# A change to a kernel

A Trainium2 kernel in raw Bass. Each change is traced through the code before it is run; then its result is given, and at the end why.

## The kernel

This version passes the check below. Parts that the changes do not touch are left out, as marked.

~~~python
from contextlib import ExitStack
import concourse.bass as bass
from concourse import mybir
F32 = mybir.dt.float32
BF16 = mybir.dt.bfloat16
U32 = mybir.dt.uint32
ALU = mybir.AluOpType
ACT = mybir.ActivationFunctionType
AX = mybir.AxisListType
ENGINE = mybir.EngineType
EVERY_ENGINE = [ENGINE.PE, ENGINE.Activation, ENGINE.Pool, ENGINE.DVE, ENGINE.SP]
P = 128
CT = 4
CW = CT * P
# ... lines 15 to 18 left out
class Core:
# ... lines 20 to 26 left out
        self.bank = [ctx.enter_context(nc.psum_tensor(f"bank{i}", [P, 512], F32)) for i in range(8)]
# ... lines 28 to 49 left out
    def sb(self, name, shape, dt=F32, ctx=None):
        return (ctx or self.ctx).enter_context(self.nc.sbuf_tensor(name, shape, dt))
    def sem(self, name):
        handle = self.nc.alloc_semaphore(name=name)
        self.part_sems.append(handle)
        return handle
# ... lines 56 to 62 left out
    def norm_vector(self, L, c):
# ... lines 64 to 77 left out
        for i in range(CT):
            last = v.tensor_scalar(self.xn[:, i, :], tile(i), self.meanvar[:, i, 0:1], self.rstd[:, i:i + 1],
                                   ALU.subtract, ALU.mult)
        last.then_inc(self.ln_xn, 1)
    def norm_pool(self, L):
        self.nc.gpsimd.wait_ge(self.ln_ve, L + 1)
        self.nc.gpsimd.tensor_tensor(self.rstd[:], self.veps[:], self.mhalf[:, 0:CT], ALU.pow)\
            .then_inc(self.ln_rs, 1)
    def norm_tensor(self, L):
        pe = self.nc.tensor
        pe.wait_ge(self.ln_xn, L + 1)
        if not isinstance(L, int) or L > 0:
            pe.wait_ge(self.ln_ev, L)
        for i in range(CT):
            last = pe.transpose(self.bank[7][:, i * P:(i + 1) * P], self.xn[:, i, :], self.ident[:])
        last.then_inc(self.ln_tr, 1)
    def norm_scalar(self, L, dst):
        self.nc.scalar.wait_ge(self.ln_tr, L + 1)
        self.nc.scalar.activation(dst, self.bank[7][:], ACT.Copy).then_inc(self.ln_ev, 1)
def constants(k):
    nc = k.nc
    loaded, zeroed, made = k.sem("x_loaded"), k.sem("const_zeroed"), k.sem("const_made")
    with nc.Block() as block:
        @block.sync
        def _(sp):
            sp.dma_start(k.X[:], k.t["x"].rearrange("(t p) d -> p t d", p=P)).then_inc(loaded, 16)
            sp.wait_ge(loaded, 16)
        @block.gpsimd
        def _(pool):
            nc.gpsimd.memset(k.ident[:], 0.0)
            nc.gpsimd.memset(k.ones[:], 1.0)
            nc.gpsimd.memset(k.mhalf[:], -0.5).then_inc(zeroed, 1)
            pool.wait_ge(zeroed, 1)
            nc.gpsimd.affine_select(out=k.ident[:], in_=k.ident[:], compare_op=ALU.not_equal, fill=1.0, base=0,
                                    pattern=[[-1, P]], channel_multiplier=1).then_inc(made, 1)
        @block.vector
        def _(dve):
            dve.wait_ge(made, 1)
            nc.vector.tensor_copy(k.identb[:], k.ident[:])
def mamba(k):
    nc, t, N, C = k.nc, k.t, k.N, k.C
    DI = t["in_proj_w"].shape[1] // 2
    H = DI // P
    NS = t["A_log"].shape[1]
    R = t["dt_proj_w"].shape[0]
    FB = t["ffn_w1"].shape[1] // P
    KC = t["conv_w"].shape[1]
    PAD = KC - 1
    L0 = k.L
    bank = k.bank
    tmp = ExitStack()
    sb = lambda name, shape, dt=F32: k.sb(name, shape, dt, tmp)
    with tmp:
        inw = sb("inw", [P, 2 * DI])
        g1 = sb("g1", [P, 1])
        b1 = sb("b1", [P, 1])
        g2 = sb("g2", [P, 1])
        b2 = sb("b2", [P, 1])
        cw = sb("cw", [P, H, KC])
        cb = sb("cb", [P, H])
        xpw = sb("xpw", [P, H, R + 2 * NS])
        xpw3 = sb("xpw3", [P, H, 3, 2 * NS])
        dtw = sb("dtw", [R, DI])
        dtb = sb("dtb", [P, H])
        A = sb("A", [P, H, NS])
        Dp = sb("Dp", [P, H])
        outw = sb("outw", [P, H, P])
        w1 = sb("m_w1", [P, FB * P])
        w1b = sb("m_w1b", [P, FB])
        w2 = sb("m_w2", [P, FB, P])
        w2b = sb("m_w2b", [1, P])
        xo = sb("xo", [P, k.T, P])
        xi = sb("xi", [P, H, PAD + N])
        sz = sb("sz", [P, H, N])
        xc = sb("xc", [P, H, N])
        dt = sb("dt", [P, H, N])
        dtx = sb("dtx", [P, H, N])
        BC3 = sb("BC3", [96, N], BF16)
        sel = sb("sel", [96, 2 * NS, P], BF16)
        rt1 = sb("rt1", [96, CW])
        rt2 = sb("rt2", [96, CW])
        hib = sb("hib", [96, CW], BF16)
        midb = sb("midb", [96, CW], BF16)
        lr = sb("lr", [R, CW])
        dBx = sb("dBx", [P, 2, H, CW])
# ... lines 163 to 168 stand in the diff
        s_r2 = k.sem("m_r2")
        s_ve2 = k.sem("m_ve2")
        s_xo = k.sem("m_xo")
        s_un = k.sem("m_un")
        s_in = k.sem("m_in")
        s_inev = k.sem("m_inev")
        s_cv = k.sem("m_conv")
        s_xc = k.sem("m_xc")
        s_xd = k.sem("m_xd")
        s_xde = k.sem("m_xde")
        s_bc = k.sem("m_bc")
        s_dtm = k.sem("m_dtm")
        s_dta = k.sem("m_dta")
        s_sp = k.sem("m_softplus")
        s_dt = k.sem("m_dt")
        s_dtx = k.sem("m_dtx")
        s_A = k.sem("m_A")
        wloads = [
            (inw[:], t["in_proj_w"]), (g1[:], t["ln1_g"].rearrange("(p o) -> p o", o=1)),
            (b1[:], t["ln1_b"].rearrange("(p o) -> p o", o=1)), (g2[:], t["ln2_g"].rearrange("(p o) -> p o", o=1)),
            (b2[:], t["ln2_b"].rearrange("(p o) -> p o", o=1)),
            (cw[:], t["conv_w"].rearrange("(h p) k -> p h k", p=P)),
            (cb[:], t["conv_b"].rearrange("(h p) -> p h", p=P)),
            (xpw[:], t["x_proj_w"].rearrange("(h p) k -> p h k", p=P)),
            (dtw[:], t["dt_proj_w"]), (dtb[:], t["dt_proj_b"].rearrange("(h p) -> p h", p=P)),
            (A[:], t["A_log"].rearrange("(h p) n -> p h n", p=P)), (Dp[:], t["D"].rearrange("(h p) -> p h", p=P)),
            (outw[:], t["out_proj_w"].rearrange("(h p) d -> p h d", p=P)),
            (w1[:], t["ffn_w1"]), (w1b[:], t["ffn_b1"].rearrange("(f p) -> p f", p=P)),
            (w2[:], t["ffn_w2"].rearrange("(f p) d -> p f d", p=P)),
            (w2b[:], t["ffn_b2"].rearrange("(o d) -> o d", o=1)),
        ]
        with nc.Block() as block:
            @block.sync
            def _(sp):
                with nc.allow_non_contiguous_dma(reason="small weights"):
                    for dst, src in wloads:
                        sp.dma_start(dst, src).then_inc(wl, 16)
            @block.gpsimd
            def _(pool):
                nc.gpsimd.memset(sel[:], 0.0)
                nc.gpsimd.memset(state[:], 0.0)
                nc.gpsimd.memset(xi[:, :, 0:PAD], 0.0).then_inc(sel0, 1)
                pool.wait_ge(sel0, 1)
                for part in range(3):
                    last = nc.gpsimd.affine_select(out=sel[:], in_=sel[:], compare_op=ALU.not_equal, fill=1.0,
                                                   base=-32 * part, pattern=[[-1, 2 * NS], [0, P]],
                                                   channel_multiplier=1)
                    last.then_inc(selm, 1)
                    pool.wait_ge(selm, part + 1)
                for c in range(C):
                    k.norm_pool(L0 + c)
                    pool.wait_ge(s_ve2, c + 1)
                    nc.gpsimd.tensor_tensor(r2[:], r2[:], k.mhalf[:, 0:CT], ALU.pow).then_inc(s_r2, 1)
            @block.vector
            def _(dve):
                dve.wait_ge(wl, 16 * len(wloads))
                for p in range(3):
                    last = nc.vector.tensor_copy(xpw3[:, :, p, :], xpw[:, :, R:R + 2 * NS])
                last.then_inc(s_A, 1)
                def norm(c):
                    L = L0 + c
                    v = nc.vector
                    tile = lambda i: k.X[:, c * CT + i, :]
                    for i in range(CT):
                        last = v.bn_stats(k.stats[:, i, :], tile(i))
                    last.then_inc(k.ln_st, 1)
                    v.wait_ge(k.ln_st, L + 1)
                    for i in range(CT):
                        last = v.bn_aggr(k.meanvar[:, i, :], k.stats[:, i, :])
                    last.then_inc(k.ln_mv, 1)
                    v.wait_ge(k.ln_mv, L + 1)
                    v.tensor_scalar(k.veps[:], k.meanvar[:, :, 1], EPS, None, ALU.add).then_inc(k.ln_ve, 1)
                    v.wait_ge(k.ln_rs, L + 1)
                    for i in range(CT):
                        last = v.tensor_scalar(xo[:, c * CT + i, :], tile(i), k.meanvar[:, i, 0:1],
                                               k.rstd[:, i:i + 1], ALU.subtract, ALU.mult)
                    last.then_inc(s_xo, 1)
                    v.tensor_tensor(r2[:], k.meanvar[:, :, 1], k.rstd[:], ALU.mult).then_inc(s_un, 1)
                    v.wait_ge(s_un, 3 * c + 1)
                    v.tensor_tensor(r2[:], r2[:], k.rstd[:], ALU.mult).then_inc(s_un, 1)
# ... lines 249 to 254 left out
                    for i in range(CT):
                        last = v.tensor_scalar(k.xn[:, i, :], xo[:, c * CT + i, :], r2[:, i:i + 1], None, ALU.mult)
                    last.then_inc(k.ln_xn, 1)
                    v.nop().then_inc(s_un, 1)
                def conv(c):
                    a = PAD + c * CW
                    for hh in range(H):
                        acc = xc[:, hh, c * CW:(c + 1) * CW]
                        dve.wait_ge(s_inev, 2 * H * c + hh + 1)
                        n0 = KC * (c * H + hh)
                        nc.vector.tensor_scalar(acc, xi[:, hh, a - PAD:a - PAD + CW], cw[:, hh, 0:1],
                                                cb[:, hh:hh + 1], ALU.mult, ALU.add).then_inc(s_cv, 1)
                        for j in range(1, KC):
                            dve.wait_ge(s_cv, n0 + j)
                            nc.vector.scalar_tensor_tensor(
                                out=acc, in0=xi[:, hh, a - PAD + j:a - PAD + j + CW], scalar=cw[:, hh, j:j + 1],
                                in1=acc, op0=ALU.mult, op1=ALU.add).then_inc(s_cv, 1)
# ... lines 272 to 297 left out
                for c in range(C):
                    cs = slice(c * CW, (c + 1) * CW)
                    dve.wait_ge(s_sp, 2)
                    nc.vector.tensor_tensor(dt[:, :, cs], dt[:, :, cs], dtx[:, :, cs], ALU.add).then_inc(s_dt, 1)
                    dve.wait_ge(s_dt, c + 1)
                    nc.vector.tensor_tensor(dtx[:, :, cs], dt[:, :, cs], xc[:, :, cs], ALU.mult)
            @block.tensor
            def _(pe):
                pe.wait_ge(wl, 16 * len(wloads))
                pe.wait_ge(s_A, 1)
                def branches(c):
                    k.norm_tensor(L0 + c)
                    pe.wait_ge(k.ln_ev, L0 + c + 1)
                    if c:
                        pe.wait_ge(s_inev, 2 * H * c)
                    for b in range(2 * H):
                        nc.tensor.matmul(bank[b][:], inw[:, b * P:(b + 1) * P], k.xnT[:, c * CW:(c + 1) * CW],
                                         start=True, stop=True).then_inc(s_in, 1)
                def b_c_rank(c):
                    cs = slice(c * CW, (c + 1) * CW)
                    pe.wait_ge(s_xc, c + 1)
                    if c:
                        pe.wait_ge(s_bc, 8 * c)
                    for hh in range(H):
                        last = nc.tensor.matmul(bank[4][0:96, :], xpw3[:, hh].rearrange("p a b -> p (a b)"),
                                                xc[:, hh, cs], start=(hh == 0), stop=(hh == H - 1))
                    last.then_inc(s_xd, 1)
                    for hh in range(H):
                        last = nc.tensor.matmul(bank[5][0:R, :], xpw[:, hh, 0:R], xc[:, hh, cs],
                                                start=(hh == 0), stop=(hh == H - 1))
                    last.then_inc(s_xd, 1)
                def steps_dt(c):
                    pe.wait_ge(s_bc, 8 * c + 8)
                    for hh in range(H):
                        if hh or c:
                            pe.wait_ge(s_dta, 2 * (c * H + hh))
                        nc.tensor.matmul(bank[6][:], dtw[:, hh * P:(hh + 1) * P], lr[:], start=True, stop=True)\
                            .then_inc(s_dtm, 1)
                branches(0)
                for c in range(C + 1):
                    if c + 1 < C:
                        branches(c + 1)
                    if c:
                        steps_dt(c - 1)
                    if c < C:
                        b_c_rank(c)
            @block.scalar
            def _(act):
                act.wait_ge(wl, 16 * len(wloads))
                act.wait_ge(sel0, 1)
                def take_branches(c):
                    cs = slice(c * CW, (c + 1) * CW)
                    act.wait_ge(k.ln_tr, L0 + c + 1)
                    nc.scalar.activation(k.xnT[:, cs], bank[7][:], ACT.Identity, bias=b1[:], scale=g1[:])\
                        .then_inc(k.ln_ev, 1)
                    for b in range(2 * H):
                        act.wait_ge(s_in, 2 * H * c + b + 1)
                        if b < H:
                            nc.scalar.activation(xi[:, b, PAD + c * CW:PAD + (c + 1) * CW], bank[b][:], ACT.Copy)\
                                .then_inc(s_inev, 1)
                        else:
                            nc.scalar.activation(sz[:, b - H, cs], bank[b][:], ACT.Silu).then_inc(s_inev, 1)
                def take_dt(c):
                    cs = slice(c * CW, (c + 1) * CW)
                    for hh in range(H):
                        act.wait_ge(s_dtm, c * H + hh + 1)
                        nc.scalar.activation(dt[:, hh, cs], bank[6][:], ACT.Relu, bias=dtb[:, hh:hh + 1])\
                            .then_inc(s_dta, 1)
                        nc.scalar.activation(dtx[:, hh, cs], bank[6][:], ACT.Abs, bias=dtb[:, hh:hh + 1])\
                            .then_inc(s_dta, 1)
                take_branches(0)
                for c in range(C + 1):
                    if c + 1 < C:
                        take_branches(c + 1)
                    if c:
                        take_dt(c - 1)
                    if c < C:
                        cs = slice(c * CW, (c + 1) * CW)
                        act.wait_ge(s_cv, KC * H * (c + 1))
                        nc.scalar.activation(xc[:, :, cs], xc[:, :, cs], ACT.Silu).then_inc(s_xc, 1)
                act.wait_ge(s_dta, 2 * H * C)
                nc.scalar.activation(dtx[:], dtx[:], ACT.Exp, scale=-1.0).then_inc(s_sp, 1)
                nc.scalar.activation(A[:], A[:], ACT.Exp).then_inc(s_A, 1)
                act.wait_ge(s_sp, 1)
                nc.scalar.activation(dtx[:], dtx[:], ACT.Ln, bias=1.0).then_inc(s_sp, 1)
                act.wait_ge(s_A, 2)
                nc.scalar.mul(A[:], A[:], -1.0)
        k.L += C
        q_b = k.sem("q_b")
        q_c = k.sem("q_c")
# ... lines 388 to 393 stand in the diff
        q_y = k.sem("q_y")
        q_yc = k.sem("q_yc")
        q_yg = k.sem("q_yg")
        yT = sb("yT", [P, H, CW])
        o_mm = k.sem("o_mm")
        o_x1 = k.sem("o_x1")
        x1 = xo
        assert H == 2
        U = C * NS
        cols = lambda c: slice(c * CW, (c + 1) * CW)
        decay_bank = lambda u, hh: bank[2 * (u % 2) + hh]
        sum_bank = lambda hh: bank[4 + hh]
        b_bank, c_bank = bank[6], bank[7]
        def wait(engine, sem, count):
            if count > 0:
                engine.wait_ge(sem, count)
        with nc.Block() as block:
            @block.tensor
            def _(pe):
# ... lines 413 to 418 stand in the diff
                        wait(pe, o_x1, c)
                    nc.tensor.matmul(c_bank[:], sel[:, NS + n, :], BC3[:, cols(c)], start=True, stop=True)\
                        .then_inc(q_c, 1)
                def y_sum(u):
                    c, n = divmod(u, NS)
                    if n == 0:
                        wait(pe, q_yc, H * c)
                    pe.wait_ge(q_hC, u + 1)
                    for hh in range(H):
                        last = nc.tensor.matmul(sum_bank(hh)[:], k.ident[:], hC[:, u % 2, hh, :],
                                                start=(n == 0), stop=(n == NS - 1))
                    last.then_inc(q_y, 1)
                def project(c):
                    pe.wait_ge(q_yg, c + 1)
                    pe.wait_ge(q_cs, (c + 1) * NS)
                    for i in range(CT):
                        for hh in range(H):
                            last = nc.tensor.matmul(c_bank[:, i * P:(i + 1) * P], yT[:, hh, i * P:(i + 1) * P],
                                                    outw[:, hh, :], start=(hh == 0), stop=(hh == H - 1))
                    last.then_inc(o_mm, 1)
                spread(0)
                for u in range(U):
                    c, n = divmod(u, NS)
                    if n < NS - 1:
                        spread(u + 1)
                    if n:
                        y_sum(u - 1)
                    if n == NS - 1:
                        y_sum(u)
                        project(c)
                        if c + 1 < C:
                            spread(u + 1)
            @block.scalar
            def _(act):
# ... lines 453 to 458 stand in the diff
                    for hh in range(H):
                        nc.scalar.activation(decay_bank(u, hh)[:], dt[:, hh, cols(c)], ACT.Exp,
                                             scale=A[:, hh, n:n + 1]).then_inc(q_dA, 1)
                    if u >= 2:
                        keep_state(u - 2)
# ... lines 464 to 469 stand in the diff
            def _(dve):
                v = nc.vector
                def gated(c):
                    dve.wait_ge(q_y, (c + 1) * NS)
                    for hh in range(H):
                        v.scalar_tensor_tensor(out=yT[:, hh, :], in0=xc[:, hh, cols(c)], scalar=Dp[:, hh:hh + 1],
                                               in1=sum_bank(hh)[:], op0=ALU.mult, op1=ALU.add).then_inc(q_yc, 1)
                    dve.wait_ge(q_yc, H * (c + 1))
                    v.tensor_tensor(yT[:], yT[:], sz[:, :, cols(c)], ALU.mult).then_inc(q_yg, 1)
                def residual(c):
# ... lines 480 to 508 stand in the diff
        f_cp = k.sem("f_cp")
        f_h = k.sem("f_h")
        f_ev = k.sem("f_ev")
        f_y = k.sem("f_y")
        L1 = k.L
        with nc.Block() as block:
            @block.gpsimd
            def _(pool):
                for c in range(C):
                    k.norm_pool(L1 + c)
            @block.vector
            def _(dve):
                for c in range(C):
                    xt = k.X[:, c * CT:(c + 1) * CT, :]
                    nc.vector.tensor_tensor(xt, xt, x1[:, c * CT:(c + 1) * CT, :], ALU.add).then_inc(f_x, 1)
                keep, k.X = k.X, x1
                for c in range(C):
                    k.norm_vector(L1 + c, c)
                k.X = keep
                for c in range(C):
                    dve.wait_ge(f_x, c + 1)
                    dve.wait_ge(f_y, c + 1)
                    xt = k.X[:, c * CT:(c + 1) * CT, :]
                    nc.vector.tensor_tensor(xt, bank[4 + c % 2][:].rearrange("p (i d) -> p i d", i=CT), xt, ALU.add)\
                        .then_inc(f_cp, 1)
            @block.tensor
            def _(pe):
                for c in range(C):
                    k.norm_tensor(L1 + c)
                    pe.wait_ge(k.ln_ev, L1 + c + 1)
                    for f in range(FB):
                        if c:
                            pe.wait_ge(f_ev, (c - 1) * FB + f + 1)
                        nc.tensor.matmul(bank[f][:], w1[:, f * P:(f + 1) * P], k.xnT[:, c * CW:(c + 1) * CW],
                                         start=True, stop=True).then_inc(f_h, 1)
                    if c >= 2:
                        pe.wait_ge(f_cp, c - 1)
                    pe.wait_ge(f_ev, c * FB + FB)
                    for i in range(CT):
                        dst = bank[4 + c % 2][:, i * P:(i + 1) * P]
                        nc.tensor.matmul(dst, k.ones[0:1, :], w2b[:], start=True, stop=False)
                        for f in range(FB):
                            last = nc.tensor.matmul(dst, hT[c % 2][:, f, i * P:(i + 1) * P], w2[:, f, :],
                                                    start=False, stop=(f == FB - 1))
                    last.then_inc(f_y, 1)
            @block.scalar
            def _(act):
                for c in range(C):
                    act.wait_ge(k.ln_tr, L1 + c + 1)
                    nc.scalar.activation(k.xnT[:, c * CW:(c + 1) * CW], bank[7][:], ACT.Identity, bias=b2[:],
                                         scale=g2[:]).then_inc(k.ln_ev, 1)
                    for f in range(FB):
                        act.wait_ge(f_h, c * FB + f + 1)
                        if c >= 2:
                            act.wait_ge(f_y, c - 1)
                        nc.scalar.activation(hT[c % 2][:, f, :], bank[f][:], ACT.Gelu_apprx_tanh,
                                             bias=w1b[:, f:f + 1]).then_inc(f_ev, 1)
        k.L += C
def top_two(k, dve, act_sem, src, top, ti, tf, s):
    nc = k.nc
    for i in range(k.T):
        last = nc.vector.max(top[:, i, :], src[:, i, :])
    last.then_inc(s, 1)
    dve.wait_ge(s, act_sem + 1)
    for i in range(k.T):
        last = nc.vector.max_index(ti[:, i, :], top[:, i, :], src[:, i, :])
    last.then_inc(s, 1)
    dve.wait_ge(s, act_sem + 2)
    nc.vector.tensor_copy(tf[:], ti[:, :, 0:2]).then_inc(s, 1)
def experts(k, name, gated):
    nc, t, C, T, E = k.nc, k.t, k.C, k.T, k.E
    L0, bank, pre = k.L, k.bank, name
    FB = t[pre + "_w1"].shape[2] // P
    tmp = ExitStack()
    sb = lambda n, shape, dt=F32: k.sb(f"{name}_{n}", shape, dt, tmp)
    sem = lambda n: k.sem(f"{name}_{n}")
    with tmp:
        gw = sb("gw", [P, E])
        gb = sb("gb", [1, E])
        lg = sb("lg", [P, T, E])
# ... lines 589 to 610 left out
        with nc.Block() as block:
# ... lines 612 to 640 left out
            def _(dve):
# ... lines 642 to 653 left out
                nc.vector.tensor_tensor(wt[:, 1, :], ex[:], wt[:, 0, :], ALU.mult).then_inc(g_cb, 1)
                dve.wait_ge(g_cb, 5)
                dve.wait_ge(g_top, 3)
                for e in range(E):
                    if e:
                        dve.wait_ge(g_cb, 5 + 2 * e)
                    for j in range(2):
                        last = nc.vector.scalar_tensor_tensor(out=pick[:, j, :], in0=tf[:, :, j], scalar=float(e),
                                                              in1=wt[:, j, :], op0=ALU.is_equal, op1=ALU.mult)
# ... lines 663 to 666 left out
        with nc.Block() as block:
# ... lines 668 to 753 left out
            def _(dve):
# ... lines 755 to 757 left out
                def up(ep, u, c):
                    q = (ep * 2 + u) * C + c
                    for f in range(FB):
# ... lines 761 to 765 left out
                        nc.vector.tensor_tensor(hT[c % 2][:, f, :], bank[2 + f % 2][:], sg[:, f % 2, :], ALU.mult)\
                            .then_inc(s_hev, 1)
                def add(ep, u, c):
# ... lines 769 to 772 left out
                    for i in range(CT):
                        xt = k.X[:, c * CT + i, :]
                        last = nc.vector.scalar_tensor_tensor(
                            out=xt, in0=bank[4 + c % 2][:, i * P:(i + 1) * P],
                            scalar=comb[:, bass.ds(e, 1), c * CT + i], in1=xt, op0=ALU.mult, op1=ALU.add)
# ... lines 778 to 797 left out
def linear(k):
    nc, t, C, T = k.nc, k.t, k.C, k.T
    L0, bank = k.L, k.bank
    EPSA = 1e-6
    tmp = ExitStack()
    sb = lambda n, shape, dt=F32: k.sb("lin_" + n, shape, dt, tmp)
    sem = lambda n: k.sem("lin_" + n)
    with tmp:
# ... lines 806 to 812 left out
        Gn, tl, H, M = (sb(n, [P, P]) for n in ("Gn", "tl", "H", "M"))
# ... lines 814 to 816 left out
        with nc.Block() as block:
# ... lines 818 to 835 left out
            def _(act):
                for c in range(C):
                    k.norm_scalar(L0 + c, k.xnT[:, c * CW:(c + 1) * CW])
                    for i in range(c * CT, (c + 1) * CT):
# ... lines 840 to 842 left out
                        nc.scalar.activation(qk[:, i % 2, :], bank[i % 2][:, 0:2 * P], ACT.Copy).then_inc(s_ev, 1)
# ... lines 844 to 875 left out
            def _(dve):
# ... lines 877 to 885 left out
                v.tensor_scalar(diag[:], k.ident[:], nk[:, 1:2], None, ALU.mult).then_inc(s_row, 1)
# ... lines 887 to 889 left out
                v.scalar_tensor_tensor(out=Gn[:], in0=bank[2][:, 0:P], scalar=nk[:, 0:1], in1=sums[:, P:2 * P],
                                       op0=ALU.mult, op1=ALU.mult).then_inc(s_v, 1)
                dve.wait_ge(s_v, 3)
                v.scalar_tensor_tensor(out=tl[:], in0=sums[:, 0:P], scalar=EPSA, in1=sums[:, P:2 * P],
                                       op0=ALU.mult, op1=ALU.mult).then_inc(s_v, 1)
# ... lines 895 to 901 left out
                v.scalar_tensor_tensor(out=H[:], in0=Gn[:], scalar=1.0, in1=tl[:], op0=ALU.add, op1=ALU.mult)\
                    .then_inc(s_v, 1)
                dve.wait_ge(s_v, 7)
                v.tensor_scalar(H[:], H[:], gam[:], None, ALU.mult).then_inc(s_v, 1)
# ... lines 906 to 928 left out
def deep(k):
    nc, t, C, T, E = k.nc, k.t, k.C, k.T, k.E
    L0, bank = k.L, k.bank
    tmp = ExitStack()
    sb = lambda n, shape, dt=F32: k.sb("deep_" + n, shape, dt, tmp)
    sem = lambda n: k.sem("deep_" + n)
    with tmp:
# ... lines 936 to 952 left out
        with nc.Block() as block:
# ... lines 954 to 999 left out
            def _(dve):
# ... lines 1001 to 1008 left out
                v.tensor_scalar(lg[:], lg[:], sm[:], None, ALU.mult).then_inc(s_sm, 1)
# ... lines 1010 to 1014 left out
                for e in range(E):
                    if e:
                        dve.wait_ge(s_cb, 1 + e)
                    for j in range(2):
                        v.scalar_tensor_tensor(out=pick[:, j, :], in0=tf[:, :, j], scalar=float(e),
                                               in1=top[:, :, j], op0=ALU.is_equal, op1=ALU.mult)
# ... lines 1021 to 1032 left out
        with nc.Block() as block:
# ... lines 1034 to 1118 left out
            def _(dve):
                v = nc.vector
                for e in range(E):
                    for c in range(C):
# ... lines 1123 to 1127 left out
                        v.tensor_tensor(tiles(ry[c % 2]), tiles(bank[4 + c % 2]),
                                        r3[:, e, None, :].to_broadcast([P, CT, P]), ALU.add).then_inc(s_yb, 1)
                        dve.wait_ge(s_yb, q + 1)
                        for i in range(CT):
                            yt = ry[c % 2][:, i * P:(i + 1) * P]
                            last = v.tensor_scalar(yt, yt, 0.0, comb[:, e, c * CT + i:c * CT + i + 1], ALU.max, ALU.mult)
# ... lines 1134 to 1141 left out
def softmax_mixer(k, name, windowed):
    nc, t, C, T = k.nc, k.t, k.C, k.T
    bank = k.bank
# ... lines 1145 to 1154 left out
    sb = lambda n, shape, dt=F32: k.sb(f"{name}_{n}", shape, dt, tmp)
    sem = lambda n: k.sem(f"{name}_{n}")
    with tmp:
# ... lines 1158 to 1209 left out
        with nc.Block() as block:
# ... lines 1211 to 1215 left out
            def _(pool):
# ... lines 1217 to 1244 left out
                if not windowed:
# ... lines 1246 to 1250 left out
                    for i in range(2):
                        wide = lambda a: a[:, :, None].to_broadcast([P, HEADS, 1])
# ... lines 1253 to 1255 left out
            def _(dve):
# ... lines 1257 to 1262 left out
                if not windowed:
                    v.memset(norm2max[:], 0.0)
                    dve.wait_ge(lw, 16 * len(loads))
                    v.tensor_tensor(X0[:], k.X[:], bo[:, None, :].to_broadcast([P, T, P]), ALU.add)
                    v.tensor_scalar(bqkv[:, 0:P], bqkv[:, 0:P], SCALE, None, ALU.mult)
# ... lines 1268 to 1282 left out
            def _(act):
# ... lines 1284 to 1286 left out
                nc.scalar.activation(wqkv[:, 0:P], wqkv[:, 0:P], ACT.Copy, scale=SCALE)
        k.L += C
        def wait(engine, sem, count):
            if count > 0:
                engine.wait_ge(sem, count)
        inside = lambda y: 0 <= y < T
        FIRST = -5
        with nc.Block() as block:
            def qkv(pe, y):
                wait(pe, s_raw, y)
                wait(pe, s_qT, min(y - 1, T))
# ... lines 1298 to 1306 left out
            def turn_q(pe, y):
                wait(pe, s_raw, min(y + 2, T))
                turn(pe, y, qp, 6, s_tq)
            def turn_k(pe, y):
                wait(pe, s_q2, y - 2)
# ... lines 1312 to 1322 left out
            def first_pass(pe, y, g):
# ... lines 1324 to 1326 left out
                wait(pe, s_mx, y * G + (g - 1))
# ... lines 1328 to 1334 left out
            def second_pass(pe, y, g):
                if g == 0:
                    pe.wait_ge(s_q2, y + 1)
                wait(pe, s_ex, y * G + (g - 1))
# ... lines 1339 to 1346 left out
            def values(pe, y, m):
                if m == 0:
                    pe.wait_ge(s_V, y + 1)
                    wait(pe, s_osb, y)
# ... lines 1351 to 1359 left out
            def to_queries(pe, y):
                pe.wait_ge(s_osb, y + 1)
                wait(pe, s_x, y)
# ... lines 1363 to 1398 left out
            def take_raw(act, y):
                act.wait_ge(s_qkv, y + 1)
                wait(act, s_rot, 2 * (y - 2) + 1)
                nc.scalar.activation(raw[:, y % 2, :], bank[6][:, 0:3 * P], ACT.Copy).then_inc(s_raw, 1)
            def high_parts(act, y):
# ... lines 1404 to 1407 left out
                wait(act, s_tq, y - 1)
                wait(act, s_tk, y - 1)
                qk = qk_of(y)
                wide = lambda a: a[:, :, None, :].to_broadcast([P, HEADS, 3, HD])
                nc.scalar.activation(qp[y % 2][:, :, 2:5, :], wide(qk[:, 0]), ACT.Copy)
                nc.scalar.activation(kp[y % 2][:, :, 0:3, :], wide(qk[:, 1]), ACT.Copy).then_inc(s_hi, 1)
            def take_V(act, y):
                act.wait_ge(s_raw, y + 1)
                wait(act, s_pv, 4 * (y - RV + 2))
                nc.scalar.activation(V[:, y % RV, :, 0:HD], heads_of(raw[:, y % 2, 2 * P:3 * P]), ACT.Copy).then_inc(s_V, 1)
            def take_qT(act, y):
                act.wait_ge(s_tq, y + 1)
                wait(act, s_s, G * (y - 2))
                wait(act, s_q2, y - 2)
                nc.scalar.activation(qT[:, y % 3].rearrange("p g q -> p (g q)"), bf16_bank(6), ACT.Copy).then_inc(s_qT, 1)
            def take_kT(act, y, u):
                act.wait_ge(s_tk, y + 1)
                wait(act, s_t, G * (y - R + 2))
                rows = slice(64 * u, 64 * u + 64)
                nc.scalar.activation(kT[rows, y % R, :, u, :], bf16_bank(5)[rows, :].rearrange("p (g q) -> p g q", g=G),
                                     ACT.Copy).then_inc(s_kT, 1)
            def weights(act, y, w):
                n = y * G + w
                wait(act, s_pv, (n - 4) // 2 + 1)
# ... lines 1432 to 1449 left out
            def add_bias(dve, y):
                dve.wait_ge(s_qkv, y + 1)
                wait(dve, s_hi, y - 1)
                wait(dve, s_V, y - 1)
                wait(dve, s_sp, 4 * (y - 2) + 1)
                nc.vector.tensor_tensor(raw[:, y % 2, :], bank[6][:, 0:3 * P], bqkv[:], ALU.add).then_inc(s_raw, 1)
            def maximum(dve, y, g):
                dve.wait_ge(s_s, y * G + (g + 1))
                if g == 0:
                    wait(dve, s_mp, 5 * y)
                nc.vector.tensor_reduce(mx[:, 2 * g:2 * g + 2], bank[g % 2][:, 0:2 * HW].rearrange("p (j q) -> p j q", j=2),
                                        AX.X, ALU.max, negate=True).then_inc(s_mx, 1)
            def lengths(dve, y):
                v = nc.vector
                dve.wait_ge(s_raw, y + 1)
                v.tensor_tensor(square[:], qk_of(y), qk_of(y), ALU.mult).then_inc(s_nm, 1)
# ... lines 1466 to 1469 left out
            def split_maxima(dve, y):
                dve.wait_ge(s_mx, y * G + G)
                wait(dve, s_mt, y)
# ... lines 1473 to 1483 left out
            def maxima_onto_q(dve, y):
                dve.wait_ge(s_mt, y + 1)
                wait(dve, s_t, G * (y - 1))
                flat = lambda a: a.rearrange("p g q -> p (g q)")
                nc.vector.tensor_tensor(flat(q2[:, y % 2]), flat(qT[:, y % 3]), bf16_bank(5), ALU.add).then_inc(s_q2, 1)
            def take_values(dve, y):
                dve.wait_ge(s_pv, 4 * y + 4)
                wait(dve, s_t4, y)
                nc.vector.tensor_copy(osb[:].rearrange("p m q -> p (m q)"), bank[4][:]).then_inc(s_osb, 1)
            def normalise(dve, y):
                dve.wait_ge(s_t4, y + 1)
                wait(dve, s_t1, y)
                cols = bank[7][:].rearrange("p (h e) -> p h e", e=32)
                nc.vector.reciprocal(rec[:], cols[:, :, HD]).then_inc(s_rec, 1)
                dve.wait_ge(s_rec, y + 1)
                nc.vector.tensor_tensor(on[:], cols[:, :, 0:HD], rec[:, :, None].to_broadcast([P, HEADS, HD]), ALU.mult)\
                    .then_inc(s_on, 1)
            def take_features(dve, y):
                dve.wait_ge(s_t1, y + 1)
                wait(dve, s_pr, y)
# ... lines 1504 to 1531 left out
            def rotate(pool, y):
                pool.wait_ge(s_raw, y + 1)
                wait(pool, s_hi, y)
                pairs = raw[:, y % 2, 0:2 * P].rearrange("p (h d e) -> p h d e", d=HD // 2, e=2)
                for n, (x, a) in enumerate(((0, 0), (1, 1), (1, 0), (0, 1))):
                    f = cs[:, y, a, None, :].to_broadcast([P, 2 * HEADS, HD // 2])
                    last = nc.gpsimd.tensor_tensor(rot[:, n], pairs[:, :, :, x], f, ALU.mult)
# ... lines 1539 to 1551 left out
        if not windowed:
# ... lines 1553 to 1556 left out
            with nc.Block() as block:
                @block.vector
                def _(dve):
# ... lines 1560 to 1566 left out
                    v.tensor_tensor(both[:, 2:3], both[:, 0:1], both[:, 1:2], ALU.mult).then_inc(s_f, 1)
# ... lines 1568 to 1587 left out
def split_in_parts(k, pool, y, qk, qp, kp, left, s_sp, first=True):
# ... lines 1589 to 1591 left out
    wide = lambda a, n: a[:, :, None, :].to_broadcast([P, HEADS, n, HD])
# ... lines 1593 to 1608 left out
def all_keys(k, name, b, tmp):
    nc, T, bank = k.nc, k.T, k.bank
# ... lines 1611 to 1613 left out
    sb = lambda n, shape, dt=F32: k.sb(f"{name}_all_{n}", shape, dt, tmp)
    sem = lambda n: k.sem(f"{name}_all_{n}")
# ... lines 1616 to 1628 left out
        sem(n) for n in ("bias", "xs", "qkv", "raw", "split", "kt", "qt", "ev", "ks", "s", "tile_max", "mx", "mp", "mt",
                         "q2", "kv", "t", "ex", "pv", "osb", "to_q", "rec", "on", "to_d", "onT", "proj", "x"))
    with nc.Block() as block:
# ... lines 1632 to 1646 left out
        def _(act):
            copy = lambda dst, src, **kw: nc.scalar.activation(dst, src, ACT.Copy, **kw)
# ... lines 1649 to 1681 left out
    with nc.Block() as block:
# ... lines 1683 to 1728 left out
        def _(act):
            copy = lambda dst, src: nc.scalar.activation(dst, src, ACT.Copy)
# ... lines 1731 to 1745 left out
        def _(dve):
# ... lines 1747 to 1750 left out
            with dve.Fori(0, T) as y:
# ... lines 1752 to 1765 left out
                v.tensor_scalar(mx[:], gm[:], -1.0, None, ALU.mult).then_inc(s_rec, 1)
# ... lines 1767 to 1781 left out
                cols = bank[7][:].rearrange("p (h e) -> p h e", e=32)
                v.reciprocal(b["rec"][:], cols[:, :, HD]).then_inc(s_rec, 1)
                dve.wait_ge(s_rec, 2 * y + 2)
                v.tensor_tensor(b["on"][:], cols[:, :, 0:HD], b["rec"][:, :, None].to_broadcast([P, HEADS, HD]),
                                ALU.mult).then_inc(s_on, 1)
# ... lines 1787 to 1791 left out
def ffn3(k):
    nc, t, C = k.nc, k.t, k.C
    L0, bank = k.L, k.bank
# ... lines 1795 to 1797 left out
    sb = lambda n, shape, dt=F32: k.sb("f3_" + n, shape, dt, tmp)
    sem = lambda n: k.sem("f3_" + n)
    with tmp:
# ... lines 1801 to 1840 left out
        with nc.Block() as block:
# ... lines 1842 to 1894 left out
            def _(dve):
# ... lines 1896 to 1898 left out
                with dve.Fori(0, C // 2) as it:
                    for b in range(2):
                        for f in range(FB):
# ... lines 1902 to 1904 left out
                            v.scalar_tensor_tensor(out=hA[b][:, f, :], in0=bank[2 * (f % 2) + 1][:],
                                                   scalar=sc2[:, f:f + 1], in1=sg[:, f % 2, :], op0=ALU.mult,
                                                   op1=ALU.mult).then_inc(s_a, 1)
                    for b in range(2):
                        q = it * 2 + b
                        dve.wait_ge(s_y, q + 1)
                        v.tensor_tensor(ys[:], bank[b][:].rearrange("p (i d) -> p i d", i=CT),
                                        s3[:, None, :].to_broadcast([P, CT, P]), ALU.mult).then_inc(s_ys, 1)
# ... lines 1913 to 1996 left out
~~~

## The check

Each version is built for the chip and then run in the instruction-level simulator with its race detector on. The run must end, and the outputs must be finite and agree with the reference within bounds. A version can fail by a data race, a semaphore race, a deadlock, NaN or inf, wrong values, a read of memory that it has not written, or a refusal by the build. The simulator fills memory that was never written with NaN and refuses most reads of bytes that still belong to an earlier tile. The race detector takes semaphore waits and drains, with what follows from them, as order. Queue order serves between TensorE's matmuls and transposes, except in the row-tile case below; on another engine it does not order a compute instruction's write after an earlier compute instruction's read, whatever the distance. It also counts as data races, when nothing orders them, two engines on one PSUM bank and 32-partition quadrant, reads included; two matmuls from different row tiles of one tiling mode into one bank and quadrant; and two Pool instructions in which different Q7 cores both read or both write the same 16 partitions, the cores being counted from each operand's start partition. A wait on an engine's compute instruction covers its earlier compute instructions. Most reads of SBUF or PSUM bytes last written under another tensor's name are refused, padding included.

## Change 1, to the kernel above

~~~diff
--- before.py
+++ after.py
@@ -163,6 +163,7 @@
         h = sb("h", [P, 2, H, CW])
         hC = sb("hC", [P, 2, H, CW])
         Cs = sb("Cs", [P, 2, CW])
+        Bs = sb("Bs", [P, 2, CW])
         state = sb("state", [P, NS, H])
         r2 = sb("r2", [P, CT])
         wl, sel0, selm = k.sem("m_weights"), k.sem("m_sel_zeroed"), k.sem("m_sel_made")
@@ -388,6 +389,8 @@
         q_dA = k.sem("q_dA")
         q_cs = k.sem("q_cs")
         q_dBx = k.sem("q_dBx")
+        q_bs = k.sem("q_bs")
+        q_dBp = k.sem("q_dBp")
         q_h = k.sem("q_h")
         q_hC = k.sem("q_hC")
         q_st = k.sem("q_st")
@@ -413,6 +416,7 @@
                 def spread(u):
                     c, n = divmod(u, NS)
                     wait(pe, q_dBx, u)
+                    wait(pe, q_bs, u)
                     nc.tensor.matmul(b_bank[:], sel[:, n, :], BC3[:, cols(c)], start=True, stop=True).then_inc(q_b, 1)
                     wait(pe, q_cs, u)
                     if n == 0:
@@ -453,6 +457,11 @@
                 def keep_state(u):
                     act.wait_ge(q_h, H * (u + 1))
                     nc.scalar.activation(state[:, u % NS, :], h[:, u % 2, :, CW - 1], ACT.Copy).then_inc(q_st, 1)
+                def copy_b(u):
+                    act.wait_ge(q_dBx, u + 1)
+                    wait(act, q_dBp, u - 1)
+                    nc.scalar.activation(Bs[:, u % 2, :], b_bank[:], ACT.Copy).then_inc(q_bs, 1)
+                copy_b(0)
                 for u in range(U):
                     c, n = divmod(u, NS)
                     wait(act, q_h, H * (u - 1))
@@ -464,6 +473,8 @@
                     act.wait_ge(q_c, u + 1)
                     wait(act, q_hC, u - 1)
                     nc.scalar.activation(Cs[:, u % 2, :], c_bank[:], ACT.Copy).then_inc(q_cs, 1)
+                    if u + 1 < U:
+                        copy_b(u + 1)
                 for u in (U - 2, U - 1):
                     keep_state(u)
             @block.vector
@@ -480,29 +491,48 @@
                     dve.wait_ge(o_mm, c + 1)
                     xt = x1[:, c * CT:(c + 1) * CT, :]
                     v.tensor_tensor(xt, c_bank[:].rearrange("p (i d) -> p i d", i=CT), xt, ALU.add).then_inc(o_x1, 1)
+                def first_dBx(u):
+                    dve.wait_ge(q_b, u + 1)
+                    wait(dve, q_h, H * (u - 1))
+                    v.tensor_tensor(dBx[:, u % 2, 0], dtx[:, 0, cols(u // NS)], b_bank[:], ALU.mult).then_inc(q_dBx, 1)
+                first_dBx(0)
                 for u in range(U):
                     c, n = divmod(u, NS)
-                    dve.wait_ge(q_b, u + 1)
-                    v.tensor_tensor(dBx[:, u % 2], dtx[:, :, cols(c)], b_bank[:, None, :].to_broadcast([P, H, CW]),
-                                    ALU.mult).then_inc(q_dBx, 1)
+                    if u + 1 < U and n < NS - 1:
+                        first_dBx(u + 1)
                     dve.wait_ge(q_dBx, u + 1)
                     wait(dve, q_hC, u - 1)
                     wait(dve, q_st, max(u - 1, (u - NS + 1) if c else 0))
                     for hh in range(H):
                         dve.wait_ge(q_dA, H * u + hh + 1)
+                        if hh:
+                            dve.wait_ge(q_dBp, u + 1)
                         v.tensor_tensor_scan(h[:, u % 2, hh, :], decay_bank(u, hh)[:], dBx[:, u % 2, hh, :],
                                              state[:, n, hh:hh + 1], ALU.mult, ALU.add).then_inc(q_h, 1)
                     if n == NS - 1:
                         gated(c)
                         residual(c)
+                        if u + 1 < U:
+                            first_dBx(u + 1)
             @block.gpsimd
             def _(pool):
+                def other_dBx(u):
+                    pool.wait_ge(q_bs, u + 1)
+                    wait(pool, q_h, H * (u - 1))
+                    nc.gpsimd.tensor_tensor(dBx[:, u % 2, 1], dtx[:, 1, cols(u // NS)], Bs[:, u % 2, :], ALU.mult)\
+                        .then_inc(q_dBp, 1)
+                other_dBx(0)
                 for u in range(U):
+                    ends = u % NS == NS - 1
+                    if u + 1 < U and not ends:
+                        other_dBx(u + 1)
                     pool.wait_ge(q_h, H * (u + 1))
                     pool.wait_ge(q_cs, u + 1)
                     wait(pool, q_y, u - 1)
                     nc.gpsimd.tensor_tensor(hC[:, u % 2], h[:, u % 2], Cs[:, u % 2, None, :].to_broadcast([P, H, CW]),
                                             ALU.mult).then_inc(q_hC, 1)
+                    if u + 1 < U and ends:
+                        other_dBx(u + 1)
         hT = [dtx[:].rearrange("p h n -> p (h n)")[:, b * FB * CW:(b + 1) * FB * CW].rearrange("p (f w) -> p f w", f=FB)
               for b in range(2)]
         f_x = k.sem("f_x")
~~~

### Trace

1. The diff, hunk by hunk.
 - Hunk 1 adds `Bs` [P, 2, CW] F32 in SBUF, 4096 bytes per partition.
 - Hunk 2 adds semaphores `q_bs` and `q_dBp`.
 - Hunk 3: `spread(u)` on PE also waits `q_bs >= u` before overwriting `b_bank` (bank 6).
 - Hunk 4: ACT gains `copy_b(u)`, bank 6 into `Bs[:, u % 2]`; `copy_b(0)` runs before the loop.
 - Hunk 5: ACT runs `copy_b(u + 1)` at the end of trip u.
 - Hunk 6: DVE computes only half 0 of `dBx`, one step ahead, and waits `q_dBp` before scan hh=1. Pool computes half 1 from `dtx` and `Bs`, one step ahead, or after `hC` where a chunk ends.

2. Operands and space. `first_dBx` takes `dtx[:, 0, ...]` from SBUF and `b_bank[:]` from PSUM, both [128, 512], into SBUF. The Trainium skill allows a Vector instruction one PSUM tensor input, so this is legal. `other_dBx` takes `dtx`, `Bs` and `dBx`, all SBUF, so Pool never touches PSUM, which is the point of `Bs`. `copy_b` is an fp32 Copy from PSUM to SBUF. All start at partition 0. The full space total cannot be formed because N is not printed; growth is 4 KiB.

3. Does anything read unwritten bytes? `Bs[:, 0]` is written by `copy_b(0)` (`q_bs` = 1) before `other_dBx(0)`, which has `pool.wait_ge(q_bs, u + 1)`. `Bs[:, 1]` is likewise written by `copy_b(1)` before `other_dBx(1)`. `dBx[:, 0, 0]` comes from `first_dBx(0)` and `dBx[:, 0, 1]` from `other_dBx(0)`. Scan (0, 0) waits `q_dBx >= 1` and scan (0, 1) waits `q_dBp >= 1`. Between them the halves cover everything the old broadcast multiply wrote, with the same factors: `dtx` at `cols(u // NS)` and row n of B.

4. Pool now reads `dtx`, whose last writer is DVE in the preceding block, without an increment. Is that ordered? The printed ACT loop of this block reads `dt`, also written by DVE there, and its first decay on trip 0 has no wait on `s_dt` or anything after it. A version that passes the detector therefore gets that order from the end of the `with nc.Block()`. The same boundary separates `dtx` from Pool, and later separates Pool's reads from the writes to `hT`, which views `dtx`.

5. Bank 6 accesses. Per step u: PE writes, DVE reads, ACT reads, PE writes again.
 - `first_dBx(u)` waits `q_b >= u + 1`, after matmul u.
 - `copy_b(u)` has `act.wait_ge(q_dBx, u + 1)`, after DVE's read and hence after the matmul. DVE and ACT therefore never read bank 6 together, which the Trainium skill counts as a collision even for two reads.
 - `spread(u + 1)` waits `q_dBx >= u + 1` and `q_bs >= u + 1`, so both readers are finished.
 - `first_dBx(u + 1)` waits for that matmul, so it too follows `copy_b(u)`.
 With u=5: matmul 5, DVE gives `q_dBx`=6, ACT gives `q_bs`=6, then matmul 6. The chain is strict.

6. Reuse of `Bs`. `copy_b(u)` overwrites slot u % 2, last read by `other_dBx(u - 2)`, whose increment makes `q_dBp` = u - 1. The line is `wait(act, q_dBp, u - 1)`. For u=2 it is `q_dBp >= 1`, exactly `other_dBx(0)`. The earlier ACT write to that slot is ordered through the same Pool read.

7. Reuse of `dBx`. Does running ahead overwrite a slot that a scan still reads? `first_dBx(u + 1)` runs before scan u and writes slot (u+1) % 2, last read by scan u-1. Its wait is `q_h >= H * u`, so both scans of u-1 are done. With u=4: `first_dBx(5)` writes slot 1, waits `q_h >= 8`, scans 0 to 3. Pool's `other_dBx(u + 1)` has the same count for half 1. Halves 0 and 1 are disjoint bytes, so DVE and Pool do not meet.

8. Scan reads of half 0: `dve.wait_ge(q_dBx, u + 1)` stands after `first_dBx(u + 1)` in the queue, but the count u + 1 belongs to `first_dBx(u)`, and only DVE increments it. Each new semaphore also has a single incrementing engine. No wait can be met by a different increment.

9. Deadlock, first trips. PE: `spread(0)` gives `q_b`=1. DVE: `first_dBx(0)` gives `q_dBx`=1. ACT: `copy_b(0)` gives `q_bs`=1. PE's b matmul of `spread(1)` then has `q_dBx`=1 and `q_bs`=1, giving `q_b`=2. DVE at u=0 passes `first_dBx(1)`, with no `q_h` wait since the count is 0. ACT does decay 0, then `Cs` 0, and then `copy_b(1)` with `q_dBx`=2. Pool: `other_dBx(0)`, then `other_dBx(1)` after `q_bs`=2, neither needing a scan. Scan (0, 1) has `q_dBp`=1. `hC(0)` follows.

10. Deadlock, middle trip u=5 away from a chunk end. DVE wants `q_b`=7 for `first_dBx(6)` before scan 5. The b matmul of `spread(6)` needs `copy_b(5)`, which ACT runs at the end of trip 4. Trip 4 needs `q_h >= 6` (scans to 2), `q_c`=5, `q_hC >= 3`, `q_dBx`=6 and `q_dBp >= 4`. DVE has finished scans through 4 and `first_dBx(5)`, so those follow. PE reaches `spread(6)` after `y_sum(3)`, which needs `hC(3)`. Pool reaches `hC(3)` after `other_dBx(4)`, which needs `copy_b(4)` and `q_h >= 6`. Scan (5, 1) needs `other_dBx(5)`, placed before `hC(4)`, needing `q_bs`=6 and `q_h >= 8`. Every dependency points to an earlier step.

11. Chunk end, u = NS - 1. ACT blocks in `copy_b(NS)` on `q_dBx >= NS + 1`, which DVE supplies only after `gated(0)` and `residual(0)`. Does either need ACT beyond this point? `gated` needs `y_sum(u)`, hence `hC(u)`, hence scan u and `Cs` u. Decay u, `keep_state(u - 2)` and `Cs` u all precede `copy_b(NS)` on ACT. Pool on this trip runs `hC(u)` before `other_dBx(u + 1)`, so it is not stuck on `q_bs`. `project` needs `q_yg` and `q_cs` = NS, both available. PE then issues `spread(NS)`: `q_dBx`=NS and `q_bs`=NS are already met, so `first_dBx(NS)` proceeds and releases ACT. The cycle does not close. On the last trip u = U - 1 every look-ahead on ACT, DVE and Pool is guarded by `u + 1 < U`.

12. Neighbours. `wait(dve, q_hC, u - 1)` still guards `h`, and the `q_st` wait still guards `state`. The decay banks are still released by `q_h`. The removed DVE wait on `q_b` moved into `first_dBx`. Pool's two adjacent instructions work on the same partitions from start 0, each core on its own 16, so no core crosses. `other_dBx(u + 1)` touches nothing that `hC(u)` writes.

13. Weighing. No unordered pair, cycle, illegal operand or unwritten read was found. The riskiest new access is ACT's read of bank 6 beside DVE's read and PE's next write; it is closed by `act.wait_ge(q_dBx, u + 1)` and `wait(pe, q_bs, u)`. What remains open is the unformed space total, with small growth. The forecast is a pass.

Verdict before the run: it passes the check (chance of passing: 91 in 100).

### Result

The version passed the check. It also gave the right result on a Trainium2 chip.

## Why change 1 passed

A near version failed with a data race:

~~~text
PsumBankConflict: PSUM bank conflict (core 0): Activation READ(bank6) and the earlier DVE READ(bank6) both use PSUM bank 6, partitions 0-31, and nothing orders them: the earlier instruction is DVE instruction #157 and engine Activation is only synchronized with DVE instructions through #156.
Prior Instruction I-1844 : DVE TensorTensor wait:S[q_b]>=1 out=[dt.float32@dBx_set:[[2048, 128], [1, 512]]] in=[dt.float32@dtx_set:[[4096, 128], [1, 512]], dt.float32@bank6_set:[[512, 128], [1, 512]]] op=AluOpType.mult  update:S[q_dBx]++1
[cut]
~~~

From that version to this one:

~~~diff
--- before.py
+++ after.py
@@ -459,5 +459,5 @@
                     nc.scalar.activation(state[:, u % NS, :], h[:, u % 2, :, CW - 1], ACT.Copy).then_inc(q_st, 1)
                 def copy_b(u):
-                    act.wait_ge(q_b, u + 1)
+                    act.wait_ge(q_dBx, u + 1)
                     wait(act, q_dBp, u - 1)
                     nc.scalar.activation(Bs[:, u % 2, :], b_bank[:], ACT.Copy).then_inc(q_bs, 1)
@@ -492,8 +492,13 @@
                     xt = x1[:, c * CT:(c + 1) * CT, :]
                     v.tensor_tensor(xt, c_bank[:].rearrange("p (i d) -> p i d", i=CT), xt, ALU.add).then_inc(o_x1, 1)
+                def first_dBx(u):
+                    dve.wait_ge(q_b, u + 1)
+                    wait(dve, q_h, H * (u - 1))
+                    v.tensor_tensor(dBx[:, u % 2, 0], dtx[:, 0, cols(u // NS)], b_bank[:], ALU.mult).then_inc(q_dBx, 1)
+                first_dBx(0)
                 for u in range(U):
                     c, n = divmod(u, NS)
-                    dve.wait_ge(q_b, u + 1)
-                    v.tensor_tensor(dBx[:, u % 2, 0], dtx[:, 0, cols(c)], b_bank[:], ALU.mult).then_inc(q_dBx, 1)
+                    if u + 1 < U and n < NS - 1:
+                        first_dBx(u + 1)
                     dve.wait_ge(q_dBx, u + 1)
                     wait(dve, q_hC, u - 1)
@@ -508,4 +513,6 @@
                         gated(c)
                         residual(c)
+                        if u + 1 < U:
+                            first_dBx(u + 1)
             @block.gpsimd
             def _(pool):
@@ -517,5 +524,6 @@
                 other_dBx(0)
                 for u in range(U):
-                    if u + 1 < U:
+                    ends = u % NS == NS - 1
+                    if u + 1 < U and not ends:
                         other_dBx(u + 1)
                     pool.wait_ge(q_h, H * (u + 1))
@@ -524,4 +532,6 @@
                     nc.gpsimd.tensor_tensor(hC[:, u % 2], h[:, u % 2], Cs[:, u % 2, None, :].to_broadcast([P, H, CW]),
                                             ALU.mult).then_inc(q_hC, 1)
+                    if u + 1 < U and ends:
+                        other_dBx(u + 1)
         hT = [dtx[:].rearrange("p h n -> p (h n)")[:, b * FB * CW:(b + 1) * FB * CW].rearrange("p (f w) -> p f w", f=FB)
               for b in range(2)]
~~~

The easiest place to break is bank 6, which DVE and ACT both read each step. `first_dBx(u)` waits `q_b`, reads `b_bank` and increments `q_dBx`; `copy_b(u)` starts with `act.wait_ge(q_dBx, u + 1)`, so ACT's read follows DVE's. `wait(pe, q_dBx, u)` and `wait(pe, q_bs, u)` then hold the next matmul until both reads end.

The near version had `act.wait_ge(q_b, u + 1)` there. One matmul increment released both readers, and the message names the pair: Activation reading bank6 and DVE instruction #157 (I-1844, `wait:S[q_b]>=1`), with ACT synchronized only through #156. The deciding rule is that two engines may not access one bank and quadrant unordered, reads included. It comes from the check, the message and the PSUM page alike.

The Pool order differs too, and that is a separate matter from the race. With the near version's order, `other_dBx(u + 1)` ahead of `hC(u)` at a chunk end, Pool waits for `copy_b(u + 1)`. Under either ACT wait that copy needs `spread(u + 1)`, which PE issues only after `project(c)`, hence after `gated(c)` and `hC(u)`: likely a deadlock (no run shows it). `not ends`, and `other_dBx(u + 1)` placed after `hC(u)` there, keep it open.

The trace in hindsight. The forecast was right. Step 5 decided it: `act.wait_ge(q_dBx, u + 1)` puts ACT's read of bank 6 after DVE's, and the near version's message shows the conflict without it. Step 11 closed the liveness risk at a chunk end. One remark in step 4 fits only the kernel before the change. The counts in steps 6, 7, 9 and 10 agree when recounted. Step 4 says that nothing makes ACT wait before its first decay; in this version `copy_b(0)` stands before it with `act.wait_ge(q_dBx, u + 1)`. Step 4 rested on an inference about the end of `nc.Block()`, and missed that printed waits also order Pool's read of `dtx`: `q_bs` follows `q_dBx`, and `first_dBx(0)` stands behind the `dtx` write on DVE. Step 2 could not form the space total because N is not printed; the accepted build settles that doubt.

To carry over. When a second engine is given a read of a PSUM bank, check that the two reads are ordered with each other, not merely both behind the matmul; then walk the places where the queue order changes, here the chunk end, for a cycle through the new wait.
